# A change to a kernel

A Trainium2 kernel in raw Bass. Each change is traced through the code before it is run; then its result is given, and at the end why.

## The inputs

From the reference program:

~~~python
kernel_name = 'mk_recurrent_d1_jaxref_r8_1856e0'
~~~

The reference program's inputs, by name, type and shape:

~~~text
L0_attn_x: float32 [2, 1024, 512]
L0_attn_w_qkv: float32 [1536, 512]
L0_attn_b_qkv: float32 [1536]
L0_attn_w_out: float32 [512, 512]
L0_attn_b_out: float32 [512]
L0_ffn_w_gate: float32 [8, 170, 64]
L0_ffn_w_up: float32 [8, 170, 64]
L0_ffn_w_down: float32 [8, 64, 170]
~~~

## The kernel

This version passes the check below. Parts that the changes do not touch are left out, as marked.

~~~python
import concourse.bass as bass
from concourse import mybir
from contextlib import ExitStack
B, S, D, H = 2, 1024, 512, 32
HD = D // H
T = B * S
P = 128
KT = D // P
CH = 512
NCH = T // CH
TT = CH // P
OC = 8
HO, DO = 1366 // OC, D // OC
HID = OC * HO
HT = -(-HID // P)
GRP = HO // 2
EPS = 1e-5
TRIPLES = [(1, 2, 3), (1, 4, 5), (1, 7, 6), (2, 4, 6), (2, 5, 7), (3, 4, 7), (3, 6, 5)]
QH = 4
NQ = H // QH
QUADS = B * NQ
KB = S // P
ROWS_QK = 3 * HD
ROWS_MAX = ROWS_QK + 3
ROWS_ALL = ROWS_MAX + 2
HALF = P // 2
PAIRS = QH // 2
M_SCALE = 2.0 ** 15
SLOTS = 3
INV_SCALE = 4.0
X_SCALE = 2.0 ** 8
# ... lines 32 to 34 left out
A_SCALE = 2.0 ** -7
QK_SCALE = A_SCALE / X_SCALE
MASKED = -1.0e9 * INV_SCALE * (W_LARGEST * A_SCALE) ** 2
LOWEST = -3.0e38
# ... lines 39 to 42 left out
    by = [[None] * OC for _ in range(OC)]
    by[0][0] = (0, 1.0)
    for i in range(1, OC):
        by[i][i] = (0, 1.0)
        by[i][0] = (i, 1.0)
        by[0][i] = (i, -1.0)
# ... lines 49 to 54 left out
NQK = 2 * KT
TILES = NQK + TT
LN_STEPS = 4 + 4 + 1 + 4 + 4
NSIG = 3
# ... lines 59 to 62 left out
def max_tiles():
    out = []
    for half in range(2):
        for qb in range(4 * half, KB):
            keys = min(CH, P * (qb + 1) - CH * half)
# ... lines 68 to 73 left out
def masked_tile(qb, k0, keys):
    return k0 + keys == (qb + 1) * P
MRING = 3
# ... lines 77 to 79 left out
ROWS_AT = 5
# ... lines 81 to 88 left out
STEPS = steps()
NST = len(STEPS)
# ... lines 91 to 97 left out
PSLOTS = 5
CONSTS = 15
LATE = [t % SLOTS for t in (QUADS - 3, QUADS - 2)]
FCH = [2, 3, 0, 1]
FTILES = 2 * HT + TT
# ... lines 103 to 108 stand in the diff
        return at, at % MRING
    if u == QUADS:
        return QUADS * NITEM - 1, (QUADS * NITEM - 1) % MRING
    return u * NITEM - 1 + i, (i - 1) % MRING
def interleave(first, ahead, lead):
    main = []
    for n in range(NST):
        if n >= LAG:
            main.append(("products", 0, n - LAG, 4 * COLS[n - LAG]))
        elif not first:
            main.append(("products", -1, NST + n - LAG, 4 * COLS[NST + n - LAG]))
        main += [("scores", 0, (n, pair), COLS[n] + P * len(STEPS[n][1]) * (n in DIAG)) for pair in range(2)]
    items = [(1, i) for i in range(LEAD, NITEM)] if ahead else []
    items += [(2, i) for i in (range(LEAD) if lead else [ROWS_AT])] if ahead else []
    cost = [PARTS_COST if i == ROWS_AT else MAXT[i - (i > ROWS_AT)][3] * MAXT[i - (i > ROWS_AT)][5] + 64 for _, i in items]
    whole, done, out, spent = sum(m[3] for m in main) * (1 if lead else LAST_PACE), 0, [], 0
    for m in main:
        out.append(m[:3])
        done += m[3]
        while items and (spent + cost[0] / 2) * whole <= done * (sum(cost) + spent):
            spent += cost.pop(0)
            out.append(("maximum", *items.pop(0)))
    return out + [("maximum", *x) for x in items]
def work_order():
    early = [(0, i) for i in range(NITEM) if i != ROWS_AT] + [(1, i) for i in range(LEAD)]
    tiles = [(j, p) for j in range(NCH) for p in range(FTILES)]
    order, given = [], 0
    for n, tile in enumerate(tiles):
        order.append(("ffn", *tile))
        due = max(n + 1 - F_FIRST, 0) * len(early) // (len(tiles) - F_FIRST)
        order += [("maximum", *x) for x in early[given:due]]
        given = max(given, due)
    for t in range(QUADS):
        for kind, a, b in interleave(t == 0, t + 1 < QUADS, t + 2 < QUADS):
            if kind == "scores":
# ... lines 144 to 149 stand in the diff
    f32, bf16, f16, i32 = mybir.dt.float32, mybir.dt.bfloat16, mybir.dt.float16, mybir.dt.int32
    ALU, ACT, AX = mybir.AluOpType, mybir.ActivationFunctionType, mybir.AxisListType
    q_scr = nc.dram_tensor("q_scr", [B, 2, D, S], f16, kind="Internal").ap()
    k_scr = nc.dram_tensor("k_scr", [B, 2, D, S], f16, kind="Internal").ap()
    c_scr = nc.dram_tensor("c_scr", [ROWS_MAX - ROWS_QK, PAIRS, S], f16, kind="Internal").ap()
    x_scr = nc.dram_tensor("x_scr", [2, P, 2 * KT * CH], f16, kind="Internal").ap()
    v_scr = nc.dram_tensor("v_scr", [T, D], f32, kind="Internal").ap()
    g_scr = nc.dram_tensor("g_scr", [T, D], f32, kind="Internal").ap()
    o_scr = nc.dram_tensor("o_scr", [B, 2, NQ, P, CH], f32, kind="Internal").ap()
    r_scr = nc.dram_tensor("r_scr", [B, 2, NQ, QH, CH], f32, kind="Internal").ap()
    xf = x.rearrange("b s d -> (b s) d")
    outf = out.rearrange("b s d -> (b s) d")
    top = ExitStack()
    with top:
        def alloc(stack, name, shape, dt):
            return stack.enter_context(nc.sbuf_tensor(name, shape, dt))
        def sem(name):
            return top.enter_context(nc.semaphore(name))
        psum = top.enter_context(nc.psum_tensor("psum", [P, 8, CH], f32))
        banks = [psum[:, i, :] for i in range(8)]
# ... lines 170 to 172 left out
        causal = alloc(top, "causal", [P, 2, P], bf16)
        unit = alloc(top, "unit", [P, 2, P], bf16)
        ahead = alloc(top, "ahead", [P, CH], bf16)
# ... lines 176 to 179 left out
        out_scale = alloc(top, "out_scale", [P, 1], f32)
        gate_half = alloc(top, "gate_half", [P, 1], f32)
        down_half = alloc(top, "down_half", [P, 1], f32)
        OW = alloc(top, "OW", [P, 2, KT, D], f16)
# ... lines 184 to 186 left out
        Vs = [alloc(top, f"Vs{i}", [P, KB, 2 * QH * HD], f32) for i in range(SLOTS)]
        mx = [alloc(top, f"mx{i}", [P, 2, PAIRS, KB], f32) for i in range(2)]
        mx2 = [alloc(top, f"mx2{i}", [P, 2, PAIRS, KB // 2], f32) for i in range(2)]
        mshown = [alloc(top, f"mshown{i}", [P, CH], bf16) for i in range(2)]
        mparts = alloc(top, "mparts", [P, 3, 2, PAIRS * KB], f16)
        mrows = alloc(top, "mrows", [2 * QH * KB, P], f16)
        osum = [alloc(top, f"osum{i}", [P, CH], f32) for i in range(2)]
        N_MG, N_MD, N_HH = KT * 2 * HID // 2, HT * D // 2, HT * CH // 2
        room = alloc(top, "room", [P, N_MG + N_MD + (NSIG + 2) * CH + 2 * N_HH], f32)
        at = [0]
# ... lines 197 to 199 left out
        MG = take(N_MG).bitcast(f16).rearrange("p (t w h) -> p t w h", t=KT, w=2)
# ... lines 201 to 245 left out
        c_rows = alloc(one, "c_rows", [P, (ROWS_MAX - ROWS_QK) * PAIRS * S // P], f16)
        asum = alloc(one, "asum", [P, 3], f32)
        mean = alloc(one, "mean", [P, 3], f32)
        half = alloc(one, "half", [P, 3], f32)
# ... lines 250 to 255 left out
        probs = [alloc(two, f"probs{i}", [P, QH, CH], f32) for i in range(PSLOTS)]
        sums_room = [alloc(two, f"sums_room{i}", [P, KT, CH], f32) for i in range(2)]
        bo_row = alloc(two, "bo_row", [P, D], f32)
        den = alloc(two, "den", [P, NCH, P], f32)
        def chunk_view(x):
            return x.rearrange("p (k t) -> p k t", k=KT)
# ... lines 262 to 267 stand in the diff
        gate = [tail[3]] + late
        v_room = [Vs[i][:].rearrange("p k c -> p (k c)").rearrange("p (t d) -> p t d", d=D) for i in LATE]
        xhalf = [[x[:, t:t + 2, :] for t in (0, 2)] for x in (tail[4], probs[0], probs[1])]
        xhalf.insert(1, v_room)
        xres = [[x[t // 2][:, t % 2, :] for t in range(TT)] for x in xhalf]
# ... lines 273 to 296 left out
        mean_read = sem("mean_read")
# ... lines 298 to 319 left out
        g_stored = [sem(f"g_stored{i}") for i in range(2)]
        q_ones = sem("q_ones")
        v_ones = sem("v_ones")
        stacked = [sem(f"stacked{i}") for i in range(SLOTS)]
        max_filled = sem("max_filled")
        max_read = sem("max_read")
# ... lines 326 to 329 left out
        exp_done = sem("exp_done")
        pv_done = sem("pv_done")
        o_copied = sem("o_copied")
        o_stored = [sem(f"o_stored{i}") for i in range(2)]
        bo_loaded = sem("bo_loaded")
        den_loaded = sem("den_loaded")
        den_done = sem("den_done")
        rec_stored = sem("rec_stored")
        num_loaded = [sem(f"num_loaded{i}") for i in range(NCH)]
# ... lines 339 to 346 stand in the diff
        fin_done = sem("fin_done")
        last_done = sem("last_done")
        fin_stored = sem("fin_stored")
        NTT = 4
        ACT_DOWN = 6
# ... lines 352 to 356 left out
        m_bank = [banks[4], banks[5], banks[7]]
        pv_bank = banks[6]
        f_banks = [banks[i] for i in (6, 0, 2, 1, 3)]
# ... lines 360 to 369 left out
        SIDE_X = [0, 9, 19, 27]
        SIDE_SUM = {2: 4, 3: 13}
        SIDE_W = {n: (5 if n < 3 * KT else 14 - KT) + n - 2 * KT for n in range(2 * KT, NWT)}
        SIDE_MEAN, SIDE_TERN, SIDE_DOWN = 18, 23, 31
# ... lines 374 to 382 left out
        def _(sp):
# ... lines 384 to 419 left out
            def store(t, c):
                sp.wait_ge(o_copied, t * 2 + c + 1)
                sp.dma_start(o_scr[t // NQ, c, t % NQ], osum[c][:]).then_inc(o_stored[c], 16)
            def store_gated(j, t):
                n = j * TT + t
                sp.wait_ge(f_evac, j * FTILES + 2 * HT + t + 1)
                sp.dma_start(g_scr[FCH[j] * CH + t * P:FCH[j] * CH + (t + 1) * P, :], g_stage[n % 2]).then_inc(g_stored[n % 2], 16)
# ... lines 427 to 431 left out
            for t in range(TT):
                sp.dma_start(xin[:, t, :], xf[t * P:(t + 1) * P, :]).then_inc(x_tile_loaded[t], 16)
# ... lines 434 to 439 left out
            for w, src in enumerate((w_gate, w_up)):
                for g in range(2):
                    sp.dma_start(GN[:, w, g], src[:, g * GRP:(g + 1) * GRP, :].rearrange("j p d -> p j d")).then_inc(ffn_loaded, 16)
# ... lines 443 to 447 left out
            for c in range(NCH):
# ... lines 449 to 452 left out
                if c + 2 < NCH:
                    next_x(c + 2)
            sp.wait_ge(c_stored, 16)
            for i in range(2):
                sp.wait_ge(qk_stored[i], 16 + NCH * KT * 16)
                sp.wait_ge(v_stored[i], 16 + NCH * TT // 2 * 16)
            for i in range(SLOTS):
                for u in range(2):
# ... lines 461 to 469 stand in the diff
                        store(t - 1, 1)
                    if n == 6:
                        store(t, 0)
                if w[0] == "maximum" and w[2] == ROWS_AT and w[1] > 0:
                    maximum(w[1] - 1)
                if w[0] == "ffn":
                    if w[2] == 2 * HT - 1 and w[1] < 2:
                        x_again(w[1] + 2)
                    if w[2] > 2 * HT:
# ... lines 479 to 545 stand in the diff
                        sp.wait_ge(fin_done, c * TT + t + 1)
                    else:
                        sp.wait_ge(last_done, t + 1)
                    sp.dma_start(outf[c * CH + t * P:c * CH + (t + 1) * P, :], xres[c][t]).then_inc(fin_stored, 16)
            sp.wait_ge(fin_stored, NCH * TT * 16)
        @block.gpsimd
        def _(pool):
# ... lines 553 to 555 left out
            nc.gpsimd.memset(causal[:], 0.0).then_inc(s_const, 1)
            nc.gpsimd.memset(unit[:], 0.0).then_inc(s_const, 1)
            nc.gpsimd.memset(ones[:], 1.0).then_inc(s_const, 1)
            nc.gpsimd.memset(ahead[:], 0.0).then_inc(s_const, 1)
# ... lines 560 to 567 left out
            pool.dma_start(bv_row[:], b_qkv[2 * D:3 * D].partition_broadcast(P)).then_inc(bias_loaded, 16)
            for u in range(2):
                rows = slice(u * HALF, (u + 1) * HALF)
                pool.wait_ge(s_const, 10 + 2 * u)
                nc.gpsimd.affine_select(out=causal[rows], in_=causal[rows], compare_op=ALU.is_ge, fill=MASKED, base=0,
                                        pattern=[[HALF, 2], [-1, P]], channel_multiplier=1).then_inc(s_const, 1)
                pool.wait_ge(s_const, 11 + 2 * u)
                nc.gpsimd.affine_select(out=unit[rows], in_=unit[rows], compare_op=ALU.not_equal, fill=1.0, base=0,
                                        pattern=[[HALF, 2], [-1, P]], channel_multiplier=1).then_inc(s_const, 1)
            pool.wait_ge(s_const, 14)
            nc.gpsimd.affine_select(out=ahead[:], in_=ahead[:], compare_op=ALU.is_ge, fill=MASKED, base=CH - P,
                                    pattern=[[-1, CH]], channel_multiplier=1).then_inc(s_const, 1)
            primed = [(q3_done, 2), (exp_done, 2), (max_read, MRING), (pv_done, PSLOTS), (m_stacked, 32), (o_stored[0], 16), (o_stored[1], 16)]
            primed += [(x, 16) for x in qk_stored + v_stored]
            for n, (ring, count) in enumerate(primed):
# ... lines 583 to 589 stand in the diff
                    nc.gpsimd.tensor_tensor(qk_stage[m % 2][:, 1, :], rest[m % 2][:], qk_stage[m % 2][:, 0, :], ALU.subtract).then_inc(q3_done, 1)
            for j in range(NCH):
                for t in range(HT):
# ... lines 593 to 598 stand in the diff
                    nc.gpsimd.tensor_tensor(xres[c][t], gate[c][:, t, :], xres[c][t], ALU.add).then_inc(fin_done, 1)
        @block.scalar
        def _(act):
            def root_of(c):
                act.wait_ge(ln_step, c * LN_STEPS + 9)
                nc.scalar.activation(std[:], var_eps[:], ACT.Sqrt).then_inc(std_done, 1)
            def split_x(c, kt):
# ... lines 606 to 608 left out
                nc.scalar.activation(X16[c % 2][:, 0, kt, :], banks[(SIDE_X[c] + kt) % 2], ACT.Identity, scale=X_SCALE).then_inc(xh_done, 1)
            def high_weight(n):
# ... lines 611 to 613 left out
                src = wt_bank(n) if n < 2 * KT else banks[SIDE_W[n] % 2]
                nc.scalar.activation(hi, src, ACT.Identity, scale=wscale[:, og:og + 1]).then_inc(wh_done, 1)
            def squares(og):
                act.wait_ge(w_loaded[og], 16)
                nc.scalar.activation(dump[og], wslot[og].rearrange("p t d -> p (t d)"), ACT.Square, accum_out=wsum[:, 3 + og:4 + og]).then_inc(squared, 1)
            def copy_ternary(n):
                w, jq = divmod(n, 2)
                act.wait_ge(tt_done, n + 1)
                src = banks[(SIDE_TERN + n) % 2].bitcast(bf16)[:, 0:OC * (GRP + 1)].rearrange("p (j g o) -> p j g o", g=2, o=GRP + 1)
                nc.scalar.activation(TTs[:, w, jq * (OC // 2):(jq + 1) * (OC // 2), :].rearrange("p j (g o) -> p j g o", g=2),
                                     src[:, :, :, 0:GRP], ACT.Identity).then_inc(tt_copied, 1)
            def place_down(i):
                for k in range(OC):
                    j, sign = OCT[k][i]
                    rows = slice(DO * (k % 2), DO * (k % 2 + 1))
                    nc.scalar.mul(MDn[rows, k // 2, i, :], dtern[rows, j, :], sign).then_inc(mdn_act, 1)
            def copy_down(m):
                rows = hidden_rows(m)
                act.wait_ge(mdt_done, m + 1)
                nc.scalar.activation(MD[0:rows, m, :], banks[(SIDE_DOWN + m) % 2][0:rows].bitcast(bf16)[:, 0:D], ACT.Identity).then_inc(md_done, 1)
            def sizes():
                act.wait_ge(ffn_loaded, 6 * 16)
                act.wait_ge(asum_done, 1)
                for w in range(2):
                    nc.scalar.activation(gtern[:, w].rearrange("p g j d -> p (g j d)"), GN[:, w].rearrange("p g j d -> p (g j d)"), ACT.Abs,
                                         accum_out=asum[0:GRP, w:w + 1]).then_inc(asum_done, 1)
                nc.scalar.activation(dtern[0:DO].rearrange("p j d -> p (j d)"), DN[0:DO].rearrange("p j d -> p (j d)"), ACT.Abs,
                                     accum_out=asum[0:DO, 2:3]).then_inc(asum_done, 1)
# ... lines 642 to 691 left out
            def exponential(t, n, pair):
                act.wait_ge(s_filled, t * (2 * NST) + 2 * n + pair + 1)
                act.wait_ge(pv_done, t * NST + n + 1)
                nc.scalar.activation(probs[n % PSLOTS][:, 2 * pair:2 * pair + 2, 0:COLS[n]], s_bank[pair][:, :, 0:COLS[n]],
                                     ACT.Exp, scale=exp_scale[:, 0:1]).then_inc(exp_done, 1)
            def copy_out(t, c, n):
                act.wait_ge(pv_done, t * NST + n + 1 + PSLOTS)
                act.wait_ge(o_stored[c], t * 16 + 16)
                nc.scalar.activation(osum[c][:], pv_bank, ACT.Copy).then_inc(o_copied, 1)
            def tangent(j, p):
                tile = j * FTILES + p
                if p < 2 * HT:
                    t = p // 2
                    n, scale = hidden_rows(t), gate_half
                else:
                    t = HT + p - 2 * HT
                    n, scale = P, down_half
                act.wait_ge(f_filled, tile + 1)
                if j * FSIG + t >= NSIG:
                    if t < NSIG:
                        act.wait_ge(f_evac, j * FTILES - NSIG + t + 1)
                    elif t < HT + NSIG:
                        act.wait_ge(hl_done, j * HT + t - NSIG + 1)
                    else:
                        act.wait_ge(f_evac, tile - NSIG + 1)
                nc.scalar.activation(hid[t % NSIG][0:n], f_bank(tile)[0:n], ACT.Tanh, scale=scale[0:n, 0:1]).then_inc(f_sig, 1)
            def high(j, t):
# ... lines 719 to 731 stand in the diff
                    exponential(t, n, pair)
                    if pair == 1 and n == LAG - 2 and t > 0:
# ... lines 734 to 739 stand in the diff
                        high(j, HT - 1)
                    if p >= 2 * HT or p % 2 == 0:
# ... lines 742 to 751 stand in the diff
            meant = [0]
            def link(ins, signal, count):
                count[0] += 1
                ins.then_inc(signal, 1)
                dve.wait_ge(signal, count[0])
            def normalise_x(c, stage):
# ... lines 758 to 769 left out
                if stage == 2:
                    dve.wait_ge(ln_step, base + 8)
                    nc.vector.tensor_scalar(var_eps[:], moments[:, :, 1], EPS, None, ALU.add).then_inc(ln_step, 1)
                if stage == 3:
                    dve.wait_ge(std_done, c + 1)
                    nc.vector.reciprocal(rstd0[:], std[:]).then_inc(ln_step, 1)
                    dve.wait_ge(ln_step, base + 10)
                    nc.vector.tensor_tensor(newton[:, 0], var_eps[:], rstd0[:], ALU.mult).then_inc(ln_step, 1)
                    dve.wait_ge(ln_step, base + 11)
                    nc.vector.scalar_tensor_tensor(out=newton[:, 1], in0=newton[:, 0], scalar=-0.5, in1=rstd0[:],
                                                   op0=ALU.mult, op1=ALU.mult).then_inc(ln_step, 1)
                    dve.wait_ge(ln_step, base + 12)
                    nc.vector.scalar_tensor_tensor(out=rstd[:], in0=newton[:, 1], scalar=1.5, in1=rstd0[:],
                                                   op0=ALU.add, op1=ALU.mult).then_inc(ln_step, 1)
# ... lines 784 to 792 left out
            def low_weight(n):
                og, kt, hi, lo = weight(n)
                dve.wait_ge(wh_done, n + 1)
                src = wt_bank(n) if n < 2 * KT else banks[SIDE_W[n] % 2]
# ... lines 797 to 888 left out
            for c in range(NCH):
                for m in range(NQK):
# ... lines 891 to 909 left out
                    if c + 1 < NCH and m in LN_AT:
                        normalise_x(c + 1, LN_AT.index(m))
                for t in range(TT):
                    values(c, t)
                    if c + 1 < NCH:
# ... lines 915 to 917 left out
            def read_max(t, i):
                at, bank = position(t, i)
                s = t % 2
                dve.wait_ge(max_filled, at + 1)
                if i == ROWS_AT:
                    dve.wait_ge(m_stacked, t * 32)
                    nc.vector.tensor_copy(mrows[:], m_bank[bank][0:2 * QH * KB, 0:P // 2].bitcast(f16)).then_inc(max_read, 1)
# ... lines 925 to 936 stand in the diff
            def parts(t):
                s = t % 2
                dve.wait_ge(max_read, position(t, NITEM - 1)[0] + 1 + MRING)
                back = mx[s][:].rearrange("p u h q -> p (u h) q")[:, :, 4:8]
                nc.vector.tensor_tensor(back, back, mx2[s][:].rearrange("p u h q -> p (u h) q"), ALU.max).then_inc(max_step, 1)
                found = mx[s][:].rearrange("p u h q -> p u (h q)")
                high, low = (mparts[:, 0:2, r, :] for r in range(2))
                dve.wait_ge(max_step, t * MSTEP + 1)
                nc.vector.tensor_scalar(high, found, -1.0 / M_SCALE, None, ALU.mult).then_inc(max_step, 1)
                dve.wait_ge(max_step, t * MSTEP + 2)
                nc.vector.scalar_tensor_tensor(out=low, in0=found, scalar=-1.0 / M_SCALE, in1=high, op0=ALU.mult,
                                               op1=ALU.subtract).then_inc(max_step, 1)
            def gated(j, p):
# ... lines 950 to 953 left out
                if p < 2 * HT and p % 2:
                    dve.wait_ge(f_filled, tile + 1)
                    dve.wait_ge(f_evac, tile)
                    nc.vector.scalar_tensor_tensor(out=held, in0=f_bank(tile)[0:n], scalar=H_SCALE / 2, in1=held, op0=ALU.mult, op1=ALU.mult).then_inc(f_evac, 1)
                    return
                dve.wait_ge(f_sig, j * FSIG + t + 1)
                if t < HT:
                    nc.vector.scalar_tensor_tensor(out=held, in0=held, scalar=1.0, in1=f_bank(tile)[0:n], op0=ALU.add, op1=ALU.mult).then_inc(f_evac, 1)
                    return
                d = j * TT + t - HT
# ... lines 964 to 1022 stand in the diff
                if k >= 2:
                    pe.wait_ge(*SIDES[k - 2])
                return banks[k % 2]
            def transpose_x(c, kt):
                if kt == 0:
                    pe.wait_ge(ln_step, (c + 1) * LN_STEPS)
                bank = side(SIDE_X[c] + kt)
                for t in range(TT):
                    last = nc.tensor.transpose(bank[:, t * P:(t + 1) * P], xin[:, t, kt * P:(kt + 1) * P], identf[:])
                last.then_inc(xt_done, 1)
            def transpose_weight(n):
# ... lines 1034 to 1036 left out
                elif kt == 0:
                    pe.wait_ge(w_loaded[og], 16)
                if n >= 2 * KT:
                    bank = side(SIDE_W[n])
                else:
                    bank = wt_bank(n)
                    if n > KT:
                        pe.wait_ge(wl_done, n - KT)
                for t in range(TT):
                    last = nc.tensor.transpose(bank[:, t * P:(t + 1) * P], wslot[og][:, t, kt * P:(kt + 1) * P], identf[:])
                last.then_inc(wt_done, 1)
            def sum_squares(og):
# ... lines 1049 to 1051 left out
                bank = banks[7] if og < 2 else side(SIDE_SUM[og])
                columns = [(0, 1, 2, 3, 7), (4, 8), (5, 9), (6,)][og]
                for i in columns:
                    last = nc.tensor.matmul(bank[:, og:og + 1], ones[:], wsum[:, i:i + 1], start=(i == columns[0]), stop=(i == columns[-1]))
                last.then_inc(sum_done, 1)
# ... lines 1057 to 1063 left out
            def query_key(c, m):
                cols = slice(m * P, (m + 1) * P)
                bank = ring_bank(c * TILES + m)
# ... lines 1067 to 1117 left out
            for c in range(NCH):
# ... lines 1119 to 1133 left out
                for t in range(TT):
# ... lines 1135 to 1140 left out
                    elif t < TT - 1:
                        transpose_x(c + 1, t + 1)
            def fill_max(t, i):
                at, bank = position(t, i)
                s = t % SLOTS
                if i == 0:
                    if t == 0:
                        pe.wait_ge(q_ones, SLOTS * 2 * 16)
                        pe.wait_ge(evac_done, NCH * TILES)
                    pe.wait_ge(stacked[s], stack_uses(t))
                pe.wait_ge(max_read, at + 1)
                if i == ROWS_AT:
                    if t == 1:
                        pe.wait_ge(parts_filled, 1)
                    pe.wait_ge(max_step, t * MSTEP)
                    nc.tensor.transpose(m_bank[bank][0:3 * QH * KB, 0:P // 2].bitcast(f16), mparts[:].rearrange("p u r n -> p (u r n)"), ident16[:]
# ... lines 1157 to 1172 stand in the diff
                s = t % SLOTS
                if n == 0 and pair == 0:
                    if t == 0:
                        pe.wait_ge(f_evac, NCH * FTILES)
                    pe.wait_ge(m_stacked, t * 32 + 64)
                pe.wait_ge(exp_done, t * (2 * NST) + 2 * n + pair + 1)
                for kb, at, cols in blocks:
                    for u in range(2):
                        rows = slice(u * HALF, u * HALF + ROWS_ALL)
                        last = nc.tensor.matmul(s_bank[pair][:, u, at:at + cols], Ks[s][rows, pair, kb * P:(kb + 1) * P],
                                                Qs[s][rows, pair, (c + 1) * CH - cols:(c + 1) * CH], start=(at == 0), stop=n not in DIAG)
                if n in DIAG:
                    apart = max(blocks[-1][1] // P, 1)
                    for r in range(2):
                        for u in range(2):
                            half = slice(u * HALF, (u + 1) * HALF)
                            squares = s_bank[pair][:, u, :].rearrange("p (a q) -> p a q", q=P)[:, 0:(len(blocks) - 1) * apart + 1:apart, r * HALF:(r + 1) * HALF]
                            last = nc.tensor.matmul(squares, causal[half, r], unit[half, 0, 0:HALF].unsqueeze(1).to_broadcast([HALF, len(blocks), HALF]),
                                                    start=False, stop=(r == 1))
                last.then_inc(s_filled, 1)
            def products(t, n):
                c, blocks = STEPS[n]
                s = t % SLOTS
                if t == 0 and n == 0:
                    pe.wait_ge(v_ones, SLOTS)
                pe.wait_ge(exp_done, t * (2 * NST) + 2 * n + 2 + 2)
                if blocks[0][0] == 0 and not (t == 0 and c == 0):
                    pe.wait_ge(o_copied, t * 2 + c)
                for kb, at, cols in blocks:
                    for h in range(QH):
                        last = nc.tensor.matmul(pv_bank[32 * h:32 * h + 32, CH - cols:CH], Vs[s][:, kb, h::QH],
                                                probs[n % PSLOTS][:, h, at:at + cols], start=(kb == 0), stop=(kb == 4 * c + 3))
                last.then_inc(pv_done, 1)
            def ffn(j, p):
                tile = j * FTILES + p
                bank = f_bank(tile)
                if tile >= FRING:
                    pe.wait_ge(f_evac, tile - FRING + 1)
                elif tile in (0, 2, 4):
                    pe.wait_ge(evac_done, NCH * TILES - (4, 0, 2, 0, 1)[tile])
                else:
                    pe.wait_ge(md_done, HT - 1 + (tile == 3))
                if p < 2 * HT:
                    t, w = divmod(p, 2)
                    n = hidden_rows(t)
                    if p == 0 and j >= 2:
                        pe.wait_ge(x_back[j % 2], 16)
                    if j == 0:
                        pe.wait_ge(mg_done, (t * P + n - 1) // HO + 1)
                    for kt in range(KT):
                        wt = MG[:, kt, w, t * P:t * P + n]
                        nc.tensor.matmul(bank[0:n], wt, X16[j % 2][:, 0, kt, :], start=(kt == 0), stop=False)
                        last = nc.tensor.matmul(bank[0:n], wt, X16[j % 2][:, 1, kt, :], start=False, stop=(kt == KT - 1))
                else:
                    t = p - 2 * HT
                    tok = slice(t * P, (t + 1) * P)
                    if j == 0 and t == 0:
                        pe.wait_ge(md_done, HT)
                    for k in range(HT):
                        n = hidden_rows(k)
                        if t == 0:
                            pe.wait_ge(hl_done, j * HT + k + 1)
# ... lines 1235 to 1240 stand in the diff
                elif w[0] == "products":
# ... lines 1242 to 1264 stand in the diff
    slopes = np.float32(1.0) / np.power(np.float32(2.0), m)
    rest = slopes[:, None] * np.arange(1 - S, 1, dtype=np.float32)[None, :] * np.float32(INV_SCALE)
    parts = []
    for _ in range(3):
        parts.append(rest.astype(np.float16))
# ... lines 1270 to 1273 left out
def kernel(**inputs):
# ... lines 1275 to 1279 left out
    args = [nc.dram_tensor(n, a.shape, mybir.dt.from_np(a.dtype), kind="ExternalInput").ap() for n, a in arrays.items()]
# ... lines 1281 to 1286 left out
~~~

## The check

Each version is built for the chip and then run in the instruction-level simulator with its race detector on. The run must end, and the outputs must be finite and agree with the reference within bounds. A version can fail by a data race, a semaphore race, a deadlock, NaN or inf, wrong values, a read of memory that it has not written, or a refusal by the build. The simulator fills memory that was never written with NaN and refuses most reads of bytes that still belong to an earlier tile.

## Change 1, to the kernel above

~~~diff
--- before.py
+++ after.py
@@ -103,6 +103,8 @@
 FSIG = HT + TT
 FRING = 5
 F_FIRST = 2 * FTILES
+SUMS_AT, INVERT_AT, RECIPROCALS_AT, HIGH_AT = NQ + 1, NQ + 2, NQ + 3, NQ + 5
+PROJ_BANKS = [4, 5, 7, 4, 5, 7, 0, 1, 2, 3, 6, 4, 5, 7, 0, 1]
 def position(u, i):
     if u == 0:
         at = i - (i > ROWS_AT)
@@ -144,6 +146,8 @@
                 order.append((kind, t, *b))
             else:
                 order.append((kind, t + a, b))
+            if kind == "scores" and t == QUADS - 1 and b[1] == 1 and 1 <= b[0] <= 2 * TT:
+                order.append(("project", *divmod(b[0] - 1, 2)))
     return order + [("products", QUADS - 1, n) for n in range(NST - LAG, NST)]
 ORDER = work_order()
 def program(nc, x, w_qkv, b_qkv, w_out, b_out, w_gate, w_up, w_down, alibi, out):
@@ -262,6 +266,7 @@
         AA = [[chunk_view(room[:, (2 * i + r) * N_TILE:(2 * i + r + 1) * N_TILE].bitcast(f16)) for i in range(2)] for r, N_TILE in ((0, KT * CH // 2), (1, KT * CH // 2))]
         AH, AL = AA
         tail = [chunk_view(room[:, (2 + i) * KT * CH:(3 + i) * KT * CH]) for i in range(5)]
+        shown = [room[:, 7 * KT * CH + i * CH:7 * KT * CH + (i + 1) * CH] for i in range(2)]
         late = [chunk_view(QKs[i][:].rearrange("p a h t -> p (a h t)").bitcast(f32)) for i in LATE + [(QUADS - 1) % SLOTS]]
         num = [sums_room[0][:], sums_room[1][:], tail[0], probs[2][:]]
         rec = [tail[1], tail[2]]
@@ -339,8 +344,10 @@
         rec_loaded = [sem(f"rec_loaded{i}") for i in range(2)]
         tok_loaded = [sem(f"tok_loaded{i}") for i in range(NCH)]
         att_done = sem("att_done")
+        att_late = sem("att_late")
         ah_done = sem("ah_done")
         al_done = sem("al_done")
+        al_late = sem("al_late")
         proj_done = sem("proj_done")
         proj_read = sem("proj_read")
         gated_done = sem("gated_done")
@@ -461,9 +468,51 @@
                     sp.dma_start(Qs[i][u * HALF + ROWS_QK:u * HALF + ROWS_MAX], c_scr).then_inc(q_ones, 16)
             for i in range(SLOTS):
                 load(i)
+            def denominators(c):
+                src = o_scr[c // 2, c % 2].rearrange("q (h x d) t -> x d (q h) t", x=2, d=HD)[1, 0]
+                sp.dma_start(den[:, c, :], src.rearrange("n (a t) -> n a t", t=P)).then_inc(den_loaded, 16)
+            def inverted(c):
+                sp.wait_ge(den_done, c + 1)
+                sp.dma_start(r_scr[c // 2, c % 2].rearrange("q h (a t) -> (q h) a t", t=P), den[:, c, :]).then_inc(rec_stored, 16)
+            def reciprocals(c):
+                sp.wait_ge(rec_stored, max(c + 1, 2) * 16)
+                if c >= 2:
+                    sp.wait_ge(att_done, 2 * KT)
+                for kt in range(KT):
+                    src = r_scr[c // 2, c % 2, 2 * kt:2 * kt + 2].rearrange("u h t -> (u h) t").unsqueeze(1)
+                    sp.dma_start(rec[c % 2][:, kt], src.to_broadcast([2 * QH, HD, CH])).then_inc(rec_loaded[c % 2], 16)
+            def sums(c):
+                for kt in range(KT):
+                    src = o_scr[c // 2, c % 2, 2 * kt:2 * kt + 2].rearrange("u (h x d) t -> x (u h) d t", x=2, d=HD)
+                    sp.dma_start(num[c][:, kt], src[0]).then_inc(num_loaded[c], 16)
+            def gates(c):
+                sp.dma_start(gate[c], g_scr[c * CH:(c + 1) * CH, :].rearrange("(t p) d -> p t d", p=P)).then_inc(tok_loaded[c], 16)
+            def residuals(c):
+                for t in range(0, TT, 2):
+                    src = xf[c * CH + t * P:c * CH + (t + 2) * P, :].rearrange("(t p) d -> p t d", p=P)
+                    sp.dma_start(xhalf[c][t // 2], src).then_inc(tok_loaded[c], 16)
             def beside(w):
                 if w[0] == "scores" and w[3] == 1:
                     t, n = w[1], w[2]
+                    if t == 0 and n == 0:
+                        store_gated(NCH - 1, TT - 1)
+                    if t == SUMS_AT and n == 0:
+                        sp.dma_start(bo_row[:], b_out.partition_broadcast(P)).then_inc(bo_loaded, 16)
+                        for c in range(2):
+                            sp.wait_ge(o_stored[c], NQ * 16 + 16)
+                            denominators(c)
+                        for c in range(2):
+                            sums(c)
+                    if t == INVERT_AT and n == 0:
+                        for c in range(2):
+                            sp.wait_ge(g_stored[c], NCH * TT // 2 * 16)
+                        gates(0)
+                        residuals(0)
+                    if t == RECIPROCALS_AT and n == 0:
+                        for c in range(2):
+                            inverted(c)
+                        for c in range(2):
+                            reciprocals(c)
                     if n == 0 and SLOTS - 2 <= t <= QUADS - 3:
                         load(t + 2)
                     if n == 3 and t > 0:
@@ -479,67 +528,31 @@
                         store_gated(w[1], w[2] - 2 * HT - 1)
                     if w[2] == 0 and w[1] > 0:
                         store_gated(w[1] - 1, TT - 1)
-            def denominators(c):
-                src = o_scr[c // 2, c % 2].rearrange("q (h x d) t -> x d (q h) t", x=2, d=HD)[1, 0]
-                sp.dma_start(den[:, c, :], src.rearrange("n (a t) -> n a t", t=P)).then_inc(den_loaded, 16)
-            def inverted(c):
-                sp.wait_ge(den_done, c + 1)
-                sp.dma_start(r_scr[c // 2, c % 2].rearrange("q h (a t) -> (q h) a t", t=P), den[:, c, :]).then_inc(rec_stored, 16)
-            def reciprocals(c):
-                sp.wait_ge(rec_stored, c * 16 + 16)
-                if c >= 2:
-                    sp.wait_ge(att_done, (c - 1) * KT)
-                for kt in range(KT):
-                    src = r_scr[c // 2, c % 2, 2 * kt:2 * kt + 2].rearrange("u h t -> (u h) t").unsqueeze(1)
-                    sp.dma_start(rec[c % 2][:, kt], src.to_broadcast([2 * QH, HD, CH])).then_inc(rec_loaded[c % 2], 16)
-            def sums(c):
-                for kt in range(KT):
-                    src = o_scr[c // 2, c % 2, 2 * kt:2 * kt + 2].rearrange("u (h x d) t -> x (u h) d t", x=2, d=HD)
-                    sp.dma_start(num[c][:, kt], src[0]).then_inc(num_loaded[c], 16)
-            def gates(c):
-                sp.dma_start(gate[c], g_scr[c * CH:(c + 1) * CH, :].rearrange("(t p) d -> p t d", p=P)).then_inc(tok_loaded[c], 16)
-            def residuals(c):
-                for t in range(0, TT, 2):
-                    src = xf[c * CH + t * P:c * CH + (t + 2) * P, :].rearrange("(t p) d -> p t d", p=P)
-                    sp.dma_start(xhalf[c][t // 2], src).then_inc(tok_loaded[c], 16)
             last_quad = ORDER.index(("scores", QUADS - 1, 0, 0))
             for w in ORDER[:last_quad]:
                 beside(w)
-            sp.dma_start(bo_row[:], b_out.partition_broadcast(P)).then_inc(bo_loaded, 16)
-            for c in range(2):
-                sp.wait_ge(o_stored[c], NQ * 16 + 16)
-                denominators(c)
-            for c in range(2):
-                sums(c)
-            store_gated(NCH - 1, TT - 1)
-            for c in range(2):
-                sp.wait_ge(g_stored[c], NCH * TT // 2 * 16)
-            residuals(0)
-            inverted(0)
-            reciprocals(0)
+            store(QUADS - 2, 1)
             sp.wait_ge(s_filled, (QUADS - 1) * (2 * NST))
-            gates(0)
             gates(1)
-            store(QUADS - 2, 1)
-            inverted(1)
-            reciprocals(1)
-            store(QUADS - 1, 0)
+            gates(2)
             sp.wait_ge(pv_done, (QUADS - 1) * NST + PSLOTS)
             residuals(1)
+            store(QUADS - 1, 0)
             sp.wait_ge(o_stored[0], QUADS * 16 + 16)
             denominators(2)
             sums(2)
+            inverted(2)
+            reciprocals(2)
+            sp.wait_ge(pv_done, (QUADS - 1) * NST + PSLOTS + 6)
+            residuals(2)
             store(QUADS - 1, 1)
-            inverted(2)
             sp.wait_ge(o_stored[1], QUADS * 16 + 16)
             denominators(3)
-            reciprocals(2)
             sums(3)
             inverted(3)
             reciprocals(3)
-            for c in range(2, NCH):
-                gates(c)
-                residuals(c)
+            gates(3)
+            residuals(3)
             for c in range(NCH):
                 for t in range(TT):
                     if c < NCH - 1:
@@ -583,7 +596,7 @@
                 nc.gpsimd.memset(primer[:, n:n + 1], 0.0).then_inc(ring, count)
             nc.gpsimd.memset(mparts[:, 2], 0.0).then_inc(parts_filled, 1)
             for i in range(SLOTS):
-                nc.gpsimd.memset(Vs[i][:, :, QH * HD:], 1.0).then_inc(v_ones, 1)
+                nc.gpsimd.memset(Vs[i][:, :, QH * HD:], 1.0 / QK_SCALE).then_inc(v_ones, 1)
             for c in range(NCH):
                 for m in range(NQK):
                     pool.wait_ge(evac_done, c * TILES + m + 1)
@@ -593,6 +606,15 @@
                     n = hidden_rows(t)
                     pool.wait_ge(hh_done, j * HT + t + 1)
                     nc.gpsimd.tensor_tensor(HLs[0:n, t, :], hid[t % NSIG][0:n], HHs[0:n, t, :], ALU.subtract).then_inc(hl_done, 1)
+            for c in range(2):
+                pool.wait_ge(num_loaded[c], KT * 16)
+                pool.wait_ge(rec_loaded[c], KT * 16)
+                for kt in range(KT):
+                    nc.gpsimd.tensor_tensor(num[c][:, kt, :], num[c][:, kt, :], rec[c][:, kt, :], ALU.mult).then_inc(att_done, 1)
+            for c in range(2):
+                for kt in range(KT):
+                    pool.wait_ge(ah_done, c * KT + kt + 1)
+                    nc.gpsimd.tensor_tensor(AL[c][:, kt, :], num[c][:, kt, :], AH[c][:, kt, :], ALU.subtract).then_inc(al_done, 1)
             for c in range(NCH - 1):
                 for t in range(TT):
                     pool.wait_ge(gated_done, c * TT + t + 1)
@@ -719,13 +741,13 @@
                 n = hidden_rows(t)
                 act.wait_ge(f_evac, j * FTILES + 2 * t + 2)
                 nc.scalar.activation(HHs[0:n, t, :], hid[t % NSIG][0:n], ACT.Identity).then_inc(hh_done, 1)
-            def high_attention(c):
+            def high_attention(c, kt):
                 if c >= 2:
                     act.wait_ge(proj_done, (c - 1) * TT)
-                for kt in range(KT):
+                    act.wait_ge(att_late, (c - 2) * KT + kt + 1)
+                else:
                     act.wait_ge(att_done, c * KT + kt + 1)
-                    nc.scalar.activation(AH[c % 2][:, kt, :], num[c][:, kt, :], ACT.Identity, scale=QK_SCALE).then_inc(ah_done, 1)
-            act.wait_ge(mean_read, 2)
+                nc.scalar.activation(AH[c % 2][:, kt, :], num[c][:, kt, :], ACT.Identity).then_inc(ah_done, 1)
             for w in ORDER:
                 if w[0] == "scores":
                     t, n, pair = w[1:]
@@ -734,6 +756,8 @@
                         copy_out(t - 1, 1, ENDS[1])
                     if pair == 1 and n == ENDS[0] + LAG - 1:
                         copy_out(t, 0, ENDS[0])
+                    if pair == 1 and t == HIGH_AT and n < 2 * KT:
+                        high_attention(*divmod(n, KT))
                 if w[0] == "ffn":
                     j, p = w[1:]
                     if p == 2 * HT:
@@ -742,10 +766,10 @@
                         tangent(j, p)
                     if p < 2 * HT and p % 2 == 0 and p:
                         high(j, p // 2 - 1)
-            high_attention(0)
             copy_out(QUADS - 1, 1, ENDS[1])
-            for c in range(1, NCH):
-                high_attention(c)
+            for c in range(2, NCH):
+                for kt in range(KT):
+                    high_attention(c, kt)
         @block.vector
         def _(dve):
             scaled = [0]
@@ -925,12 +949,14 @@
                     return
                 qb, u, pair, n, k0, keys = max_tile(i)
                 dst = mx[s][:, u, pair:pair + n, qb:qb + 1] if k0 == 0 else mx2[s][:, u, pair:pair + n, qb - 4:qb - 3]
-                if n == 1 and masked_tile(qb, k0, keys):
+                if masked_tile(qb, k0, keys):
                     dve.wait_ge(s_const, CONSTS)
                     dve.wait_ge(max_read, at - 1 + MRING)
-                    nc.vector.tensor_tensor_reduce(out=mshown[at % 2][:, 0:keys], in0=m_bank[bank][:, 0:keys], in1=ahead[:, CH - keys:], scale=1.0,
-                                                   scalar=LOWEST, op0=ALU.add, op1=ALU.max, accum_out=dst.rearrange("p h q -> p (h q)")
-                                                   ).then_inc(max_read, 1)
+                    for hh in range(n):
+                        cols = slice(hh * keys, (hh + 1) * keys)
+                        last = nc.vector.tensor_tensor_reduce(out=mshown[at % 2][:, cols], in0=m_bank[bank][:, cols], in1=ahead[:, CH - keys:], scale=1.0,
+                                                              scalar=LOWEST, op0=ALU.add, op1=ALU.max, accum_out=dst[:, hh, :])
+                    last.then_inc(max_read, 1)
                     return
                 nc.vector.tensor_reduce(dst, m_bank[bank][:, 0:n * keys].rearrange("p (n k) -> p n k", n=n), AX.X, ALU.max
                                         ).then_inc(max_read, 1)
@@ -964,59 +990,61 @@
                 if d >= 2:
                     dve.wait_ge(g_stored[d % 2], d // 2 * 16)
                 nc.vector.scalar_tensor_tensor(out=g_stage[d % 2], in0=held, scalar=1.0, in1=f_bank(tile), op0=ALU.add, op1=ALU.mult).then_inc(f_evac, 1)
+            def invert(c):
+                dve.wait_ge(den_loaded, max(c + 1, 2) * 16)
+                nc.vector.reciprocal(den[:, c, :], den[:, c, :]).then_inc(den_done, 1)
             for w in ORDER:
+                if w == ("scores", INVERT_AT, 0, 0):
+                    invert(0)
+                    invert(1)
                 if w[0] == "maximum":
                     read_max(w[1], w[2])
                     if w[2] == NITEM - 1:
                         parts(w[1])
                 if w[0] == "ffn":
                     gated(w[1], w[2])
-            def invert(c):
-                dve.wait_ge(den_loaded, max(c + 1, 2) * 16)
-                nc.vector.reciprocal(den[:, c, :], den[:, c, :]).then_inc(den_done, 1)
             def normalise(c):
                 dve.wait_ge(num_loaded[c], KT * 16)
-                dve.wait_ge(rec_loaded[c % 2], (c // 2 + 1) * KT * 16)
+                dve.wait_ge(rec_loaded[c % 2], 2 * KT * 16)
                 for kt in range(KT):
-                    nc.vector.tensor_tensor(num[c][:, kt, :], num[c][:, kt, :], rec[c % 2][:, kt, :], ALU.mult).then_inc(att_done, 1)
+                    nc.vector.tensor_tensor(num[c][:, kt, :], num[c][:, kt, :], rec[c % 2][:, kt, :], ALU.mult).then_inc(att_late, 1)
             def low(c):
-                if c >= 2:
-                    dve.wait_ge(proj_done, (c - 1) * TT)
                 for kt in range(KT):
                     dve.wait_ge(ah_done, c * KT + kt + 1)
-                    nc.vector.scalar_tensor_tensor(out=AL[c % 2][:, kt, :], in0=num[c][:, kt, :], scalar=QK_SCALE, in1=AH[c % 2][:, kt, :],
-                                                   op0=ALU.mult, op1=ALU.subtract).then_inc(al_done, 1)
-            def finish(c):
-                dve.wait_ge(tok_loaded[c], (1 + TT // 2) * 16)
+                    nc.vector.tensor_tensor(AL[c % 2][:, kt, :], num[c][:, kt, :], AH[c % 2][:, kt, :], ALU.subtract).then_inc(al_late, 1)
+            def finish(c, t):
+                n = c * TT + t
+                if t == 0:
+                    dve.wait_ge(tok_loaded[c], (1 + TT // 2) * 16)
+                dve.wait_ge(proj_done, n + 1)
+                if n >= 2:
+                    dve.wait_ge(gated_done, n - 1)
+                nc.vector.scalar_tensor_tensor(out=shown[t % 2], in0=banks[PROJ_BANKS[n]], scalar=out_scale[:, 0:1], in1=bo_row[:],
+                                               op0=ALU.mult, op1=ALU.add).then_inc(proj_read, 1)
+                dve.wait_ge(proj_read, n + 1)
+                nc.vector.scalar_tensor_tensor(out=gate[c][:, t, :], in0=gate[c][:, t, :], scalar=down_half[:, 0:1], in1=shown[t % 2],
+                                               op0=ALU.mult, op1=ALU.mult).then_inc(gated_done, 1)
+                if c == NCH - 1:
+                    dve.wait_ge(gated_done, n + 1)
+                    nc.vector.tensor_tensor(xres[c][t], gate[c][:, t, :], xres[c][t], ALU.add).then_inc(last_done, 1)
+            dve.wait_ge(bo_loaded, 16)
+            finish(0, 0)
+            finish(0, 1)
+            finish(0, 2)
+            invert(2)
+            finish(0, 3)
+            normalise(2)
+            finish(1, 0)
+            low(2)
+            finish(1, 1)
+            invert(3)
+            finish(1, 2)
+            finish(1, 3)
+            normalise(3)
+            low(3)
+            for c in range(2, NCH):
                 for t in range(TT):
-                    n = c * TT + t
-                    dve.wait_ge(proj_done, n + 1)
-                    if n >= 2:
-                        dve.wait_ge(gated_done, n - 1)
-                    nc.vector.scalar_tensor_tensor(out=osum[t % 2][:], in0=banks[TT * (c % 2) + t], scalar=out_scale[:, 0:1], in1=bo_row[:],
-                                                   op0=ALU.mult, op1=ALU.add).then_inc(proj_read, 1)
-                    dve.wait_ge(proj_read, n + 1)
-                    nc.vector.scalar_tensor_tensor(out=gate[c][:, t, :], in0=gate[c][:, t, :], scalar=down_half[:, 0:1], in1=osum[t % 2][:],
-                                                   op0=ALU.mult, op1=ALU.mult).then_inc(gated_done, 1)
-                    if c == NCH - 1:
-                        dve.wait_ge(gated_done, n + 1)
-                        nc.vector.tensor_tensor(xres[c][t], gate[c][:, t, :], xres[c][t], ALU.add).then_inc(last_done, 1)
-            invert(0)
-            invert(1)
-            dve.wait_ge(bo_loaded, 16)
-            normalise(0)
-            low(0)
-            normalise(1)
-            invert(2)
-            low(1)
-            invert(3)
-            for c in range(2):
-                dve.wait_ge(o_stored[c], QUADS * 16 + 16)
-            for c in range(NCH):
-                finish(c)
-                if c + 2 < NCH:
-                    normalise(c + 2)
-                    low(c + 2)
+                    finish(c, t)
         @block.tensor
         def _(pe):
             def side(k):
@@ -1157,16 +1185,11 @@
                                         ).then_inc(max_filled, 1)
                     return
                 qb, u, pair, n, k0, keys = max_tile(i)
-                masked = masked_tile(qb, k0, keys) and n > 1
-                rows, half = slice(u * HALF, u * HALF + ROWS_MAX), slice(u * HALF, (u + 1) * HALF)
+                rows = slice(u * HALF, u * HALF + ROWS_MAX)
                 tile = m_bank[bank][:, 0:n * keys].rearrange("p (n k) -> p n k", n=n)
                 for hh in range(n):
                     last = nc.tensor.matmul(tile[:, hh, :], Qs[s][rows, pair + hh, qb * P:(qb + 1) * P], Ks[s][rows, pair + hh, k0:k0 + keys],
-                                            start=(hh == 0), stop=not masked and hh == n - 1)
-                if masked:
-                    for r in range(2):
-                        last = nc.tensor.matmul(tile[:, :, keys - P:], unit[half, r], causal[half, r].unsqueeze(1).to_broadcast([HALF, n, P]),
-                                                start=False, stop=(r == 1))
+                                            start=(hh == 0), stop=(hh == n - 1))
                 last.then_inc(max_filled, 1)
             def scores(t, n, pair):
                 c, blocks = STEPS[n]
@@ -1235,6 +1258,30 @@
                         nc.tensor.matmul(bank, HHs[0:n, k, tok], MD[0:n, k, :], start=(k == 0), stop=False)
                         last = nc.tensor.matmul(bank, HLs[0:n, k, tok], MD[0:n, k, :], start=False, stop=(k == HT - 1))
                 last.then_inc(f_filled, 1)
+            def project(n, half):
+                c, t = divmod(n, TT)
+                tok, bank = slice(t * P, (t + 1) * P), banks[PROJ_BANKS[n]]
+                high, low = AH[c % 2], AL[c % 2]
+                if half == 0:
+                    if t == 0 and c < 2:
+                        pe.wait_ge(al_done, c * KT + KT)
+                    elif t == 0:
+                        pe.wait_ge(al_late, (c - 2) * KT + KT)
+                    if PROJ_BANKS[n] in PROJ_BANKS[:n]:
+                        before = max(i for i in range(n) if PROJ_BANKS[i] == PROJ_BANKS[n])
+                        pe.wait_ge(proj_read, before + 1)
+                    elif PROJ_BANKS[n] in (4, 5, 7):
+                        pe.wait_ge(max_read, position(QUADS, ROWS_AT)[0] + 1 + MRING)
+                    elif PROJ_BANKS[n] == 6:
+                        pe.wait_ge(o_copied, 2 * QUADS)
+                    else:
+                        pe.wait_ge(exp_done, QUADS * 2 * NST + 2)
+                for kt in range(half * KT // 2, (half + 1) * KT // 2):
+                    nc.tensor.matmul(bank, high[:, kt, tok], OW[:, 0, kt, :], start=(kt == 0), stop=False)
+                    nc.tensor.matmul(bank, high[:, kt, tok], OW[:, 1, kt, :], start=False, stop=False)
+                    last = nc.tensor.matmul(bank, low[:, kt, tok], OW[:, 0, kt, :], start=False, stop=(kt == KT - 1))
+                if half:
+                    last.then_inc(proj_done, 1)
             for w in ORDER:
                 if w[0] == "scores":
                     scores(*w[1:])
@@ -1242,23 +1289,13 @@
                     products(*w[1:])
                 elif w[0] == "maximum":
                     fill_max(*w[1:])
+                elif w[0] == "ffn":
+                    ffn(*w[1:])
                 else:
-                    ffn(*w[1:])
-            for c in range(NCH):
-                if c == 1:
-                    pe.wait_ge(o_copied, 2 * QUADS)
-                    pe.wait_ge(max_read, position(QUADS, ROWS_AT)[0] + 1 + MRING)
-                pe.wait_ge(al_done, c * KT + KT)
-                high, low = AH[c % 2], AL[c % 2]
-                for t in range(TT):
-                    tok, bank = slice(t * P, (t + 1) * P), banks[TT * (c % 2) + t]
-                    if c >= 2:
-                        pe.wait_ge(proj_read, (c - 2) * TT + t + 1)
-                    for kt in range(KT):
-                        nc.tensor.matmul(bank, high[:, kt, tok], OW[:, 0, kt, :], start=(kt == 0), stop=False)
-                        nc.tensor.matmul(bank, high[:, kt, tok], OW[:, 1, kt, :], start=False, stop=False)
-                        last = nc.tensor.matmul(bank, low[:, kt, tok], OW[:, 0, kt, :], start=False, stop=(kt == KT - 1))
-                    last.then_inc(proj_done, 1)
+                    project(*w[1:])
+            for n in range(TT, NCH * TT):
+                project(n, 0)
+                project(n, 1)
 def alibi_parts():
     import numpy as np
     m = np.arange(1, H + 1, dtype=np.float32) * np.float32(8 / H)
~~~

### Trace

1. Diff in order.
 - Constants give SUMS_AT=9, INVERT_AT=10, RECIPROCALS_AT=11 and HIGH_AT=13 (NQ=8, QUADS=16), plus `PROJ_BANKS`.
 - `work_order` inserts "project" items into quad 15.
 - `shown` is a new view of `room`. Semaphores `att_late` and `al_late` are new.
 - SP's tail loads move into `beside`, and its end is reordered.
 - The Pool memset of `Vs` becomes 1/QK_SCALE. Pool takes the multiply and AL for chunks 0 and 1.
 - ACT's `high_attention` is split per kt, loses its scale, and `mean_read` is no longer waited for.
 - DVE masks every diagonal maximum itself. `invert` is moved and `finish` is per tile.
 - PE drops the mask matmuls and gains `project`.

2. Values. QK_SCALE = 2^-7/2^8 = 2^-15, so the ones columns hold 32768. The denominator is 32768·sum and its reciprocal is 2^-15/sum. `num*rec` therefore already carries the scale that ACT and `low` used to apply. Every factor is a power of two, so the AH and AL values stay the same. All three slots get the memset.

3. Diagonal maxima with n=2. `ahead` keeps j <= p+384. The slice `ahead[:, CH-keys:]` still ends in the causal 128 columns, and each hh adds it to its own `keys` columns. `dst[:, hh, :]` is [P,1]. `mshown` is 512 wide and n*keys fits one bank. Only the last instruction increments `max_read`, keeping one per item. Can PE overwrite the bank while hh=0 is still being read? The Trainium skill's page on PSUM calls VectorE's queue strict FIFO, and its VectorE page says a next op that is not held may start earlier. The two ops share one output shape and distinct columns, and hh=0 streams ahead of hh=1, so the last increment covers both. `mshown[at%2]` reuse has `wait_ge(max_read, at-1+MRING)`, so item at-2 is finished. PE's removed matmuls carried no wait.

4. SP at t=9. `o_stored[c] >= 144` is the primer plus eight stores. Store (8,0) was already issued at t=8, n=6; can its early increments replace those of (7,0)? `copy_out(8,0)` waits `o_stored[0] >= 8*16+16 = 144` before that store can exist, so the value is reached by quad 7 alone. Store (8,1) comes later in SP's order. `num[0..1]`, `den` and `bo_row` are not used by attention, and PE's first scores waited for all of `f_evac`.

5. Inversion. Two denominator DMAs share `den_loaded`, and `max(c+1,2)*16` waits 32 for both. `invert(2)` waits 48; `denominators(3)` is issued only after `inverted(2)`, which needs `den_done >= 3`, so the fourth DMA cannot fill the count. `rec_stored` behaves alike: 32 for the first pair, then 48, then 64, each issued after the previous wait.

6. `rec` reuse. `reciprocals(2)` and `(3)` wait `att_done >= 8`, all eight Pool multiplies. Pool waits 64 on `rec_loaded[c]`, which the second round cannot touch before that. DVE waits 128. Operands on GpSimd are all SBUF: legal.

7. `room`. HO=170, HID=1360, HT=11: 5440+2816+2560+5632 = 16448 floats. AH/AL take 0..4096, the tails 4096..14336, `shown` 14336..15360, inside the room. Old tenants are FFN weights, hidden rows and possibly the stage. `gates(0)` and `residuals(0)` follow `g_stored[c] >= 128` (8 stores each), with the last store now at t=0, n=0. `rec` and AH come later still. DVE's first write of `shown` follows `tok_loaded[0] >= 48`, chained after those.

8. Late buffers. LATE is slots 1 and 2. `gates(1)` and `gates(2)` write QKs[1] and QKs[2], quads 13 and 14; `s_filled >= 15*2*NST` covers their scores. `residuals(1)` writes Vs[1] and Vs[2] after `pv_done >= 15*NST+5`, through quad 14. `residuals(2)` writes probs[0] after six products of quad 15. Is an exponential n=10 possible? Slots are indexed by local n while `pv_done` counts globally with five primed, consistent when NST is a multiple of 5; the block widths (1280 columns, then four full plus 1280) suggest 3+7=10 steps. The steps lines are left out. With 10, probs[0] serves n=0 and 5 only, and product 5 is done. probs[1] and probs[2] are filled after all stores.

9. `project` in quad 15. n=1..8 yields tiles 0..3 in two halves, on banks 4, 5, 7, 4. No maxima remain in quad 15, and the first use waits for the last `max_read`. Tile 3 waits `proj_read >= 1`. Between the halves, scores use 0-3 and products use 6, so no `first_mm` clears the group's bank. Tiles 6..9 wait `exp_done >= 32*NST+2`, the primer plus every exponential; tile 10 waits `o_copied >= 32`; tile 11 waits `proj_read >= 4`; tile 15 waits 8.

10. Cycles. PE's `project(0)` needs `al_done` 4, from Pool, from `ah_done` at ACT t=13, from `att_done`, from SP t=11, from `den_done` at DVE's t=10 point, from SP t=9: each earlier. DVE's `invert(2)` needs store(15,0), whose products PE issues without waiting for later DVE work. `finish(1,0)` needs tile 4, waiting `proj_read >= 2`. `invert(3)` needs store(15,1), free of tiles. `high_attention(3)` needs `proj_done >= 8`; tiles 4..7 need reads already ahead in DVE's order. No cycle.

11. Removed waits. `low(c)` lost `proj_done`; it still waits `ah_done`, and ACT waited `proj_done >= (c-1)*TT` before raising it, which covers AL too. DVE lost the `o_stored` waits; `osum` is no longer its target. `shown` reuse waits `gated_done >= n-1`. PE's `o_copied` wait moved to bank 6.

12. ACT lost `act.wait_ge(mean_read, 2)`. Does it protect `gate_half`/`down_half`, read by `tangent`? Their writers and the increments are in left-out lines. `tangent(0,0)` follows PE's `mg_done` wait, and the ternary weights plausibly follow the means, but no printed line proves this. It stays open.

13. Weighing. Printed waits close all new accesses. The riskiest is the early write of `room` at t=10, closed by `sp.wait_ge(g_stored[c], NCH * TT // 2 * 16)`. The remaining risk is the `mean_read` removal, a possible race on unseen lines. A pass is the forecast.

Verdict before the run: it passes the check (chance of passing: 76 in 100).

### Result

The version passed the check. It also gave the right result on a Trainium2 chip.

## Why change 1 passed

A near version failed with a semaphore race:

~~~text
SemaphoreRace: SP (I-542) waits for semaphore $181 rec_stored >= 16, which can be met by SP (I-538) (incremented it to 16) and also by SP (I-540) (incremented it to 32): on hardware the wait may pass after either.
~~~

From that version to this one:

~~~diff
--- before.py
+++ after.py
@@ -476,5 +476,5 @@
                 sp.dma_start(r_scr[c // 2, c % 2].rearrange("q h (a t) -> (q h) a t", t=P), den[:, c, :]).then_inc(rec_stored, 16)
             def reciprocals(c):
-                sp.wait_ge(rec_stored, c * 16 + 16)
+                sp.wait_ge(rec_stored, max(c + 1, 2) * 16)
                 if c >= 2:
                     sp.wait_ge(att_done, 2 * KT)
~~~

The place that could most easily have broken is the early pair of reciprocal loads. At `RECIPROCALS_AT`, SP issues `inverted(0)` and `inverted(1)` back to back. Each DMA raises `rec_stored` by 16 when it completes, and both are issued before `reciprocals(0)` waits.

The near version waited `c * 16 + 16`, so 16 for chunk 0, with both stores already in flight. Its message names exactly that: the wait for 16 "can be met by" either store. A pass after the wrong one would let the read of `r_scr` for chunk 0 start before its own store had landed.

In this version the line is `sp.wait_ge(rec_stored, max(c + 1, 2) * 16)`. Chunks 0 and 1 both wait for 32, the sum of both stores, so their order does not matter. Chunk 2 waits for 48 and chunk 3 for 64. Each later store is issued only after the previous wait has passed, so one increment set can meet each.

The rule comes from the message, and the Trainium skill's DMA page agrees: DMAs are not completed in issue order, and a count shared by two in flight does not tell which one landed. In the old order `inverted(1)` was issued only after `reciprocals(0)`, so waiting for 16 was safe. `den_loaded` has the same shape and the same cover, `max(c + 1, 2) * 16`.

The trace in hindsight. The forecast was right. Step 5 decided it: it names the shared `rec_stored` and counts 32 for the first pair, then 48, then 64, which is the line that separates this version from the near one. One clause of step 10 is false: `store(QUADS - 1, 1)` is not free of tiles, because the last products of quad 15 stand behind tiles 0 to 3 in PE's order. Tile 3 needs only `finish(0, 0)`, which DVE runs before `invert(3)`, so the conclusion of no cycle holds. The riskiest access named in step 13, the write of `room`, is not where the near version failed. Step 12 rested on left-out lines around `mean_read`; the checker found no race there, and the chip run gave the right result, but neither proves an order on every chip schedule. Step 8 inferred ten steps per quad from block widths, since the step list is left out. Step 3 reasoned about two VectorE instructions with one increment; no race was reported.

To carry over. When DMAs that share one semaphore are moved so that two are issued before the first wait, check that the wait counts both, unless the second's increment is ordered after the first's, and that the increment of each later one is ordered after the preceding wait or after the increments that this wait counts.
